# A change to a kernel

A Trainium2 kernel in raw Bass. Each change is traced through the code before it is run; then its result is given, and at the end why.

## The inputs

From the reference program:

~~~python
kernel_name = 'mk_recurrent_d2_jaxref_r8_fd8f37'
~~~

The reference program's inputs, by name, type and shape:

~~~text
L0_attn_x: float32 [4, 512, 512]
L0_attn_wq: float32 [512, 512]
L0_attn_wk: float32 [512, 128]
L0_attn_wv: float32 [512, 128]
L0_attn_wo: float32 [512, 512]
L0_ffn_W_gate: float32 [512, 8]
L0_ffn_b_gate: float32 [8]
L0_ffn_W_e: float32 [8, 512, 512]
L0_ffn_b_e: float32 [8, 512]
L1_attn_Lambda_ri: float32 [64, 2]
L1_attn_p_ri: float32 [64, 2]
L1_attn_q_ri: float32 [64, 2]
L1_attn_Vc_ri: float32 [64, 64, 2]
L1_attn_Ct_ri: float32 [1, 64, 2]
L1_attn_Bp: float32 [64, 1]
L1_attn_D: float32 [1]
L1_attn_log_step: float32 [1]
L1_ffn_weight: float32 [512, 512]
L1_ffn_weight_scale_inv: float32 [4, 4]
L1_ffn_bias: float32 [512]
~~~

## The kernel

This version passes the check below. Parts that the changes do not touch are left out, as marked.

~~~python
from contextlib import ExitStack
import numpy as np
import concourse.bass as bass
from concourse import mybir
from concourse.alu_op_type import AluOpType as ALU
ACT = mybir.ActivationFunctionType
AX = mybir.AxisListType
F32 = mybir.dt.float32
BF16 = mybir.dt.bfloat16
U32 = mybir.dt.uint32
F32R = mybir.dt.float32r
I32 = mybir.dt.int32
P = 128
NB, S, D = 4, 512, 512
KB = D // P
TPB = S // P
NT = NB * TPB
H, HD, KV = 32, 16, 8
R = H // KV
E, TOPK = 8, 2
NS = 64
MT = NT * TOPK + E - 1
MPB = -(-MT // NB)
EPS = 1e-5
NEG = -1.0e30
VW = 32
KVG = 2 * KV * HD + E
NQK = KB + 1
HALF = R // 2
BLOCKS = [(j, t) for j in range(TPB) for t in range(j, TPB)]
PAIRED = [((0, 0), (0, 1)), ((0, 2), (0, 3)), ((2, 2), (2, 3)), ((1, 1), (3, 3)), ((1, 2), (1, 3))]
# ... lines 32 to 41 stand in the diff
    token_tile = 0
    for kind in PLAN:
        units.append((kind, tile if kind == "x" else token_tile))
        tile, token_tile = tile + (kind == "x"), token_tile + (kind == "o")
    assert tile == MT
    work, at = {}, 0
    for b in range(NB):
        for h, counts in enumerate(QUARTERS[b]):
            for gap, n in enumerate(counts):
                work[b, h, gap] = [(*divmod(q, KB),) for q in range(at, at + n)]
                at += n
# ... lines 53 to 58 stand in the diff
def ended(b, h, *gaps):
# ... lines 60 to 67 stand in the diff
    return at
TURNS = turns()
# ... lines 70 to 77 stand in the diff
        stored.setdefault(divmod(q, 2), []).append(m)
        gathered.setdefault((q // 2, 0) if q > 1 and q % 2 else (max(q // 2 - 1, 0), 2), []).append(m)
    return gathered, stored, loaded
GATHERED, STORED, LOADED = rows_plan()
COLS = {}
_at = 0
for _name, _n in (("ident", P), ("half", 1), ("eps", 1), ("minus", 1), ("mask", S), ("tri", P), ("cos", TPB * 8), ("sin", TPB * 8), ("s4", 16),
                  ("lower", E * E), ("i128", NT), ("i128m", MT + 1), ("tile", MT), ("iota", P), ("tilenum", TOPK * NT), ("part", 1), ("sel", E), ("less", 1)):
    COLS[_name] = (_at, _at + _n)
    _at += _n
NCONST = _at
NFIRST = COLS["minus"][1]
def constants():
    c = np.zeros((P, NCONST), np.float32)
    def put(name, a):
        c[:, COLS[name][0]:COLS[name][1]] = np.asarray(a, np.float32).reshape(-1, COLS[name][1] - COLS[name][0])
    p = np.arange(P)
    put("ident", np.eye(P))
    put("mask", np.where(np.arange(S)[None, :] - (S - P) > p[:, None], NEG, 0.0))
    put("tri", p[:, None] < p[None, :])
    freq = (np.float32(1.0) / np.float32(10000.0) ** (np.arange(0, HD, 2, dtype=np.float32) / np.float32(HD))).astype(np.float32)
# ... lines 99 to 106 left out
    put("tile", np.arange(MT)[None, :])
    put("i128m", P * np.arange(MT + 1)[None, :])
# ... lines 109 to 147 left out
def build(nc, x_d, wq_d, wk_d, wv_d, wo_d, wg_d, bg_d, we_d, be_d, lam_d, p_d, q_d, vct_d, ct_d, bp_d, dd_d,
          step_d, wft_d, sc_d, bf_d, const_d, dft_d, out_d):
    ctx = ExitStack()
    with ctx:
# ... lines 152 to 155 left out
        def sem(name):
            return ctx.enter_context(nc.semaphore(name))
# ... lines 158 to 160 left out
        y_d = nc.dram_tensor("expert_rows", [MT * P, D], F32).ap()
        x_d2 = nc.dram_tensor("gathered_rows", [MT, P * D], F32).ap()
# ... lines 163 to 172 left out
        ident = const("ident")
# ... lines 174 to 192 left out
        slots_i = sb("slots_i", [P, MT], U32)
        eid_i = sb("eid_i", [1, MT], I32)
# ... lines 195 to 216 left out
        bank = [ps(f"bank{i}", [P, D])[:, :] for i in range(6)]
        bank67 = ps("bank67", [P, 2 * D])
        bank += [bank67[:, 0:D], bank67[:, D:2 * D]]
# ... lines 220 to 239 left out
        a_qt, a_qh, a_ql = sem("a_qt"), sem("a_qh"), sem("a_ql")
# ... lines 241 to 265 left out
        ps_t, ps_q, ps_kvg = bank[0:2], bank[2:4], bank[4:6]
# ... lines 267 to 296 left out
        eid_f = take([P, MT])
        compared = arena[:, RB_AT + 2 * NT * E:RB_AT + 2 * NT * E + MT * E]
        of_tile = take([P, TOPK * NT, 2, MT], BF16)
# ... lines 300 to 308 left out
        ahead_of, count_of = bank[4][:, 0:P], bank[4][:, P:P + E]
        of_slot = bank[4][:, 0:2 * MT]
# ... lines 311 to 320 left out
        def store_parts(e, b, half):
            e.wait_ge(a_ql, b * TPB + 2 * half + 2)
# ... lines 323 to 354 left out
        def dve_a(e, st):
# ... lines 356 to 408 left out
            def rotate(b, u, name, last=None):
# ... lines 410 to 412 left out
                for i, table in enumerate(("cos", "sin")):
                    o4 = rt[:, u % 2, i, off:off + w].rearrange("p (h c d) -> p h c d", h=heads, c=2)
                    tab = const(table)[:, u * 8:u * 8 + 8].unsqueeze(1).unsqueeze(1)
                    if last is not None and i == 1:
                        e.wait_ge(dve_steps, st.count())
                        v.tensor_tensor(o4, x4, tab.to_broadcast([P, heads, 2, 8]), ALU.mult).then_inc(last, 1)
# ... lines 419 to 422 left out
            def rope(b, u):
# ... lines 424 to 437 left out
                if (b, u) == (1, 3):
                    e.wait_ge(s4_b, 1)
                    v.tensor_copy(right_b[:, 0], bank[5][:, 3 * P:3 * P + 2 * NS].rearrange("p (n c) -> p n c", c=2)).then_inc(s4_be, 1)
# ... lines 441 to 443 left out
            def turned_low(b, u):
                e.wait_ge(a_qh, b * TPB + u + 1)
                high, low = (qk_parts[:, u // 2, c, :, (u % 2) * P:(u % 2 + 1) * P] for c in (0, 1))
                v.tensor_tensor(low, qk_turned, high.bitcast(F32), ALU.subtract).then_inc(a_ql, 1)
# ... lines 448 to 450 left out
            def sequence(b, more):
                for u in range(TPB):
                    if u == 3:
                        turned_low(b, 0)
                    elif due(b):
# ... lines 456 to 616 left out
        def dve_tap_parts(e):
            e.wait_ge(s4_parts, 1)
            nc.vector.tensor_copy(tap_parts, bank[5]).then_inc(s4_taken, 1)
        def dve_taps(e, st):
# ... lines 621 to 623 left out
            v.tensor_copy(taps[:, P:P + D], bank[5]).then_inc(dve_steps, st.one())
            e.wait_ge(dve_steps, st.count())
            v.tensor_tensor(taps[:, P:P + 1], taps[:, P:P + 1], d_c, ALU.add).then_inc(s4_row, 1)
        def pe_s4(e):
            t = nc.tensor
            e.wait_ge(s4_bw, 1)
            t.matmul(bank[5][:, 3 * P:3 * P + 2 * NS], bp_w[0:NS, :], vct[0:NS].rearrange("p n c -> p (n c)"), start=True, stop=True).then_inc(s4_b, 1)
        def pe_taps(e, c):
            t = nc.tensor
            if c == 0:
                e.wait_ge(s4_roots, 1)
                e.wait_ge(c_dft, 16 * 2 * KB)
                for part in range(2):
                    for k in range(KB):
                        i = t.matmul(bank[5][32 * k:32 * (k + 1), :], roots[:, part, k:k + 1].to_broadcast([P, 32]), dft[part][:, k, :],
                                     start=(part == 0), stop=(part == 1), skip_group_check=True)
                i.then_inc(s4_parts, 1)
            if c == 1:
                e.wait_ge(s4_taken, 1)
                t.matmul(bank[5], const("sel")[:, 0:1].to_broadcast([P, P]), tap_parts, start=True, stop=True).then_inc(s4_taps, 1)
# ... lines 644 to 712 left out
        def act_a(e):
            def normalise(b, u):
# ... lines 715 to 719 left out
                elif due(at := b * 16):
# ... lines 721 to 723 left out
            def high_parts(w, parts_of_w, blocks):
                for k in blocks:
                    nc.scalar.copy(parts_of_w[0][:, k, :], w[:, k, :]).then_inc(a_high, 1)
            def lift(b, u):
# ... lines 728 to 730 left out
                nc.scalar.copy(xh[:, u % 2].rearrange("p k t -> p (k t)"), turned_x(b, u)[:, :]).then_inc(a_xt[u % 2], 1)
            def value_columns(b, u):
                e.wait_ge(a_rope[u % 2], nth(b, u))
                nc.scalar.copy(v_tok[:, b, u, :], ps_kvg[u % 2][:, KV * HD:2 * KV * HD]).then_inc(a_v, 1)
            def turned_high(b, u):
# ... lines 736 to 739 left out
                nc.scalar.copy(high, qk_turned).then_inc(a_qh, 1)
            def behind(b, u, n, stage):
                if u >= n:
                    stage(b, u - n)
                elif due(b):
                    stage(b - 1, u - n + TPB)
            def sequence(b, more):
                for u in range(TPB):
# ... lines 748 to 758 left out
                    elif (b, u) == (NB - 1, 1):
                        load_expert(e, NB)
                    elif (b, u) == (NB - 2, 1):
                        load_expert(e, NB + 1)
                    elif due(b) and b < NB - 1 and u == 3:
                        load_expert(e, b + 1)
                    if (b, u) == (1, 0):
                        e.wait_ge(a_rest, 32)
                        nc.scalar.copy(tri_b[:, :], const("tri")).then_inc(a_cast, 1)
                        nc.scalar.copy(number_b[:, :], const("tilenum")).then_inc(a_cast, 1)
                    if (b, u) == (1, 1):
                        e.wait_ge(s4_load, 128)
                        nc.scalar.activation(bp_w[0:NS, :], ident[0:NS, :], ACT.Identity, bias=bp_c[0:NS, :], scale=0.0).then_inc(s4_bw, 1)
                        nc.scalar.activation(inv_step, log_step, ACT.Exp, scale=-1.0).then_inc(s4_step, 1)
                    if (b, u) == (1, 2):
                        nc.scalar.copy(sel_e[:, :, :], const("sel").unsqueeze(2).to_broadcast([P, E, P])).then_inc(a_cast, 1)
            normalise(0, 0)
            e.wait_ge(a_wq[0], 32)
            high_parts(wq, wq_parts, (0, 1))
            lift(0, 0)
            e.wait_ge(a_wq[1], 32)
            high_parts(wq, wq_parts, (2, 3))
            normalise(0, 1)
            e.wait_ge(a_w, 48)
            high_parts(wkvg, wkvg_parts, range(KB))
            for b in range(NB):
                sequence(b, b + 1 < NB)
            value_columns(NB - 1, TPB - 1)
            for par in range(2):
                e.wait_ge(a_add[par], 4 * NT // 2)
            e.wait_ge(r_chosen, NB)
            act_places(e)
            for n in range(4):
                exps(e, 0, 0, n)
            turned_high(NB - 1, 2)
            for n in range(4, 8):
                exps(e, 0, 0, n)
# ... lines 796 to 802 stand in the diff
        def pe_a(e):
            t = nc.tensor
            e.wait_ge(a_ones, 1)
            keep_awake(18, bank[7])
            e.wait_ge(a_load, 16)
            def turn(b, u):
                e.wait_ge(a_xn[u % 2], nth(b, u))
                if due(at := nth(b, u) - 1):
                    e.wait_ge(a_xl[u % 2], at)
                for k in range(KB):
                    i = t.transpose(turned_x(b, u)[:, k * P:(k + 1) * P], xn[:, u % 2, k * P:(k + 1) * P], ident)
                i.then_inc(a_tr[u % 2], 1)
            def turn_qk(b, u):
                e.wait_ge(a_add[u % 2], 4 * nth(b, u))
                if due(at := b * TPB + u):
                    e.wait_ge(a_ql, at)
                for k in range(NQK):
                    i = t.transpose(qk_turned[:, k, :], qk_tok[:, u % 2, k * P:(k + 1) * P], ident)
                i.then_inc(a_qt, 1)
            def sequence(b, more):
                for u in range(TPB):
                    if (b, u) in one_bank:
# ... lines 825 to 834 left out
                    for w, out, n, signal, first_block in reversed(both) if (b, u) == LAST else both:
# ... lines 836 to 846 left out
                        if signal is a_q:
# ... lines 848 to 851 left out
                            elif due(b):
# ... lines 853 to 858 left out
            keep_awake(6, bank[7])
            for b in range(NB):
                sequence(b, b + 1 < NB)
            pe_route(e)
            keep_awake(14, bank[2])
            scores(e, (0,), (0, 1), (), None)
            for par in range(2):
                e.wait_ge(a_rope[par], NT // 2)
            e.wait_ge(a_v, NT)
            scores(e, (1,), (0, 1), (0, 1), (0, 0))
            keep_awake(28, bank[0])
            pe_back(e)
            scores(e, (2, 3), (0, 1), (2, 3), (0, 0))
            turn_qk(NB - 1, 2)
            scores(e, (4, 5), (0, 1), (4, 5), (0, 0))
            e.wait_ge(r_slot_rows, 1)
            keep_awake(8, bank[4])
            turn_qk(NB - 1, 3)
            scores(e, (6, 7), (0, 1), (6, 7, 8, 9), (0, 0))
            values(e, 0, 0, ORDER[0])
            scores(e, (8,), (0, 1), (), None)
# ... lines 880 to 891 stand in the diff
                v.tensor_tensor(out, a, b, op).then_inc(dve_steps, st.one())
                e.wait_ge(dve_steps, st.count())
            def total(out, a):
                v.tensor_reduce(out, a, AX.X, ALU.add).then_inc(dve_steps, st.one())
                e.wait_ge(dve_steps, st.count())
            e.wait_ge(r_count, 1)
            ahead = ahead_of.rearrange("p (n e) -> p n e", e=E)
            counts = count_of
            cmp = compared[:, 0:E * NT].rearrange("p (e i) -> p e i", e=E)
            tt(cmp, counts.unsqueeze(2).to_broadcast([P, E, NT]), const("i128").unsqueeze(1).to_broadcast([P, E, NT]), ALU.is_gt)
            total(tiles_of, cmp)
            lower = compared[:, 0:E * E].rearrange("p (e j) -> p e j", e=E)
            tt(lower, tiles_of.unsqueeze(1).to_broadcast([P, E, E]), const("lower").rearrange("p (e j) -> p e j", e=E), ALU.mult)
            total(end_b, lower)
            v.tensor_tensor(end_a, end_b, tiles_of, ALU.add).then_inc(dve_steps, st.one())
            v.scalar_tensor_tensor(out=pos, in0=end_b.unsqueeze(1).to_broadcast([P, NT, E]), scalar=float(P), in1=ahead,
                                   op0=ALU.mult, op1=ALU.add).then_inc(dve_steps, st.one())
            e.wait_ge(dve_steps, st.count())
            tt(picks, picks, pos.unsqueeze(1).to_broadcast([P, TOPK, NT, E]), ALU.mult)
            total(slot_f, picks)
            v.tensor_copy(slots[:, :, :], slot_f).then_inc(dve_steps, st.one())
# ... lines 913 to 918 left out
        def dve_tiles(e, st):
            v = nc.vector
            e.wait_ge(a_cast, 3)
            shape = [P, TOPK * NT, MT]
            v.tensor_tensor(of_tile[:, :, 0, :], slot_q.rearrange("p k n -> p (k n)").unsqueeze(2).to_broadcast(shape),
                            const("i128m")[:, 0:MT].unsqueeze(1).to_broadcast(shape), ALU.is_equal).then_inc(dve_steps, st.one())
# ... lines 925 to 941 left out
        def dve_tokens(e, st):
            v = nc.vector
            e.wait_ge(r_back, 1)
            v.tensor_scalar(eid_f, of_slot[:, MT:2 * MT], float(P), None, ALU.mult).then_inc(dve_steps, st.one())
            e.wait_ge(dve_steps, st.count())
            v.tensor_tensor(eid_f, eid_f, of_slot[:, 0:MT], ALU.add).then_inc(r_tokens, 1)
# ... lines 948 to 951 left out
        def dve_experts(e, st):
# ... lines 953 to 955 left out
            v.tensor_tensor(cmp, end_a.unsqueeze(1).to_broadcast([P, MT, E]), const("tile").unsqueeze(2).to_broadcast([P, MT, E]), ALU.is_le)\
# ... lines 957 to 963 left out
        def pe_route(e):
# ... lines 965 to 969 left out
            t.matmul(ahead_of, tri_b[:, :], chosen_b.rearrange("p t e -> p (t e)"), start=True, stop=False, skip_group_check=True)
            for n in range(NT):
                i = t.matmul(bank[4][:, (n + 1) * E:(NT + 1) * E], ones_b[:, :], chosen_b[:, n].unsqueeze(1).to_broadcast([P, NT - n, E]),
                             start=False, stop=(n == NT - 1), skip_group_check=True)
# ... lines 974 to 995 left out
        xr = [s_tok[:, NB - 1, u] for u in (1, 2, 3)]
        xg = [take([P, D])]
        xgt = take([P, 2, D])
# ... lines 999 to 1007 left out
        xg += [be_f]
        left_b = take([P, 2, NS, 2])
        right_b = take([P, 2, NS, 2])
        lam_b = take([P, NS, 2])
        num_t = w_proj[:, KB * D + 12 * NS:KB * D + 16 * NS].rearrange("p (l r n) -> p l r n", l=2, r=2)
        num = toep[:, :].rearrange("p (c l r n) -> p c l r n", c=2, l=2, r=2)
        den_r, den_i, den_a, den_b = (take([P, NS]) for _ in range(4))
        big = [w_proj[:, KB * D + i * 4 * NS:KB * D + (i + 1) * 4 * NS].rearrange("p (a n) -> p a n", n=NS) for i in range(3)]
        tap_parts = w_proj[:, KB * D:KB * D + D]
        col = take([P, 8])
        part_sum = take([P, 2, 4])
        sums = take([P, 2, KB, 4])
        hx = take([P, 6, KB, 2])
        w_r, w_i, sq = (take([P, KB]) for _ in range(3))
        b_init = sem("b_init")
        b_first = sem("b_first")
        b_ld = sems("b_ld", 4)
        b_wo = sem("b_wo")
        b_v = sem("b_v")
        b_tm, b_me, b_mr = sem("b_tm"), sem("b_me"), sem("b_mr")
        b_s1, b_m, b_mx = sem("b_s1"), sem("b_m"), sem("b_mx")
        b_s2, b_e, b_sel, b_pv = sem("b_s2"), sem("b_e"), sem("b_sel"), sem("b_pv")
# ... lines 1030 to 1035 stand in the diff
        NLD = 2 * 3 * 2
        SELECT_AFTER = [max(n for n in range(NJ) if (j, j) in PAIRED[n // 2]) + 1 for j in range(TPB)]
        VALUES_AFTER = [max(n for n in range(NJ) for t in range(j, TPB) if (j, t) in PAIRED[n // 2]) + 1 for j in range(TPB)]
        VALUES_OF = [max(ORDER.index(j) for j, _ in pair) + 1 for pair in PAIRED]
        S1_BANK = (bank[0], bank[1], bank[5])
        S2_BANK = (bank[2], bank[3], bank[6])
        PROJECT_BANK = (7, 1, 6, 3)
        m_be = sem("m_be")
        def nth_of(per, b, h, k):
            return b * (NG * per) + (h * per + k)
        def next_group(b, h, n):
            return b + (h + n) // NG, (h + n) % NG
        def s1_bank(b, h, n):
            return S1_BANK[1 if (b, h) == (0, 0) else nth_of(NJ, b, h, n) % 3]
        def s2_bank(b, h, n):
            return S2_BANK[n % 2 if (b, h) == (0, 0) else nth_of(NJ, b, h, n) % 3]
        def load_first(e):
            e.wait_ge(b_init, 4)
            for half in range(2):
                e.wait_ge(a_ps[half], 16)
            q_rows = qk_d[0][:, 0:R * HD, :].rearrange("c (s i r) t -> c s i (r t)", s=2, r=HALF)
            k_rows = qk_d[0][:, D:D + 2 * HD, :].rearrange("c (g i) t -> c i g t", g=2)
# ... lines 1058 to 1062 left out
        def load_stack(e, b, h):
# ... lines 1064 to 1076 left out
            keys, queries, loaded = kt[:, h // 2 % 2, h % 2], qt[:, h // 2 % 2, h % 2], b_ld[h % 4]
            k_rows = qk_d[b][:, D + HD * h:D + HD * (h + 1), :]
            q_rows = qk_d[b][:, R * HD * h:R * HD * (h + 1), :].rearrange("c (s i r) t -> c s i (r t)", s=2, r=HALF)
            for s in range(2):
                for piece, (of_q, of_k) in enumerate(((0, 0), (0, 1), (1, 0))):
                    at = 64 * s + HD * piece
                    if b or h > 1:
                        e.dma_start(keys[at:at + HD].bitcast(F32), k_rows[of_k]).then_inc(loaded, 16)
                    e.dma_start(queries[at:at + HD].bitcast(F32).rearrange("i r t -> i (r t)"), q_rows[of_q, s]).then_inc(loaded, 16)
        def maximum_rows(e, b, h, s):
            e.wait_ge(b_me, nth_of(1, b, h, 1))
            at = 64 * s + ROWS
            e.dma_start(qt[at:at + 2, h // 2 % 2, h % 2].bitcast(F32), m_rows[64 * s:64 * s + 2 * HALF * TPB].bitcast(F32)).then_inc(b_mr, 16)
        def pool_b(e, st):
            g = nc.gpsimd
            def values(b):
                if due(at := nth_of(4, b, 0, 0)):
                    e.wait_ge(b_pv, at)
                e.wait_ge(a_v, (b + 1) * TPB)
                alone(e)
                g.tensor_copy(vb[:, :, :, 0:HD], v_tok[:, b].rearrange("p t (h d) -> p t h d", h=KV)).then_inc(b_v, 1)
            def select(b, h, j):
                e.wait_ge(b_e, nth_of(NJ, b, h, SELECT_AFTER[j]))
                alone(e)
                diag = pt[:, :, BLOCKS.index((j, j))]
# ... lines 1102 to 1109 stand in the diff
                    e.wait_ge(r_slot_rows, 1)
                alone(e)
                e.indirect_dma_start(xr[m % 3], None, xn_d, bass.IndirectOffsetOnAxis(ap=slots_i[:, m:m + 1], axis=0)).then_inc(m_x[m % 3], 16)
            def go(b):
                for h in range(NG):
                    if h == 0 and b > 0:
                        values(b)
                    select(b, h, 0)
                    next_gather(b, h, 0)
                    if (b, h) == (NB - 1, NG - 1):
                        for u in range(2):
                            rows(e, 0, u)
                    select(b, h, 2)
                    select(b, h, 3)
                    select(b, h, 1)
                    next_gather(b, h, 2)
            def next_gather(b, h, slot):
                for m in GATHERED.get((b * NG + h, slot), ()):
                    gather(m)
            values(0)
            for b in range(NB):
# ... lines 1131 to 1136 left out
        def turned_at(b, h):
            return bank[(0, 1)[h] if b * NG + h < 2 else 4][:, 0:P]
        def maxima(e, b, h, n):
            v = nc.vector
            s, kind = first_half(b, h, n)
# ... lines 1142 to 1145 left out
            at, heads = 0, (0, 1) if kind == 4 else (kind % 2,) * 2
            queries = QUERIES_OF[kind]
# ... lines 1148 to 1167 left out
        def dve_b(e, st):
            v = nc.vector
            def rows_of(b, h):
                e.wait_ge(b_pv, nth_of(4, b, h, 4))
                if due(at := nth_of(1, b, h, 0)):
                    e.wait_ge(b_on, at)
                v.transpose(oe.rearrange("p q c -> p (q c)"), bank[4]).then_inc(b_o, 1)
            def normalise(b, h):
                e.wait_ge(b_o, nth_of(1, b, h, 1))
                v.reciprocal(rsum, oe[:, :, HD]).then_inc(dve_steps, st.one())
                if h % 2 == 0 and due(at := b * PAIRS + h // 2):
                    e.wait_ge(b_o2, at)
                e.wait_ge(dve_steps, st.count())
                v.tensor_tensor(o2[:, :, h % 2 * HD:(h % 2 + 1) * HD], oe[:, :, 0:HD], rsum.unsqueeze(2).to_broadcast([P, QB, HD]), ALU.mult)\
                    .then_inc(b_on, 1)
            def pair_rows(b, i):
                e.wait_ge(b_on, nth_of(1, b, 2 * i, 2))
                if due(at := (b - 1 if i == 0 else b) * TPB):
                    e.wait_ge(b_p, at)
                v.transpose(ot[:, (b * PAIRS + i) % (PAIRS + 1)].rearrange("p t f -> p (t f)"), o2.rearrange("p q c -> p (q c)")).then_inc(b_o2, 1)
            def divided(b, h):
                normalise(b, h)
                if h % 2:
                    pair_rows(b, h // 2)
            def finish(b, h):
# ... lines 1193 to 1201 stand in the diff
                for h in range(1 if b == 0 else 0, NG):
                    following = next_group(b, h, 1) if b * NG + h + 1 < NB * NG else None
                    after = next_group(b, h, 2) if b * NG + h + 2 < NB * NG else None
                    if following:
                        for n in (3, 4, 5, 6):
                            maxima(e, *following, n)
                    done, later = next_group(b, h, -1), h > 0 and following
                    rows_of(*done)
                    if not later:
                        divided(*done)
                    if following:
                        for n in (7, 8, 9):
                            maxima(e, *following, n)
                        maxima_columns(e, *following)
                    if later:
                        normalise(*done)
                    if following:
                        maxima_rows(e, st, *following)
                    if later and done[1] % 2:
                        pair_rows(done[0], done[1] // 2)
                    for m in TURNS.get((b, h, 0), ()):
# ... lines 1223 to 1236 left out
                        numerators(e, st, h - 2)
                    for m in TURNS.get((b, h, 1), ()):
                        expert_x(m)
            for b in range(NB):
                go(b)
            st.close()
        def projected(e, b, u, from_bank=7):
            e.wait_ge(b_p, b * TPB + (u + 1))
            nc.scalar.copy(s_tok[:, b, u, :], bank[from_bank]).then_inc(b_s, 1)
        def exps(e, b, h, n):
            s, i = n % 2, n // 2
            e.wait_ge(b_s2, nth_of(NJ, b, h, n + 1))
            if due(at := nth_of(4, b, h, VALUES_OF[i] - 4)):
                e.wait_ge(b_pv, at)
            first, second = (BLOCKS.index(block) for block in PAIRED[i])
            nc.scalar.activation(pt[:, s, first:second + 1:second - first].rearrange("p c r q -> p c (r q)"),
                         s2_bank(b, h, n).rearrange("p (c x) -> p c x", c=2), ACT.Exp, scale=HD ** -0.5).then_inc(b_e, 1)
        def act_b(e):
            a = nc.scalar
            def expert_y(m):
                e.wait_ge(m_y, m + 1)
# ... lines 1258 to 1263 stand in the diff
                        expert_y(n)
                    else:
                        projected(e, n // TPB, n % TPB)
            def go(b):
                for h in range(1 if b == 0 else 0, NG):
                    following = next_group(b, h, 1) if b * NG + h + 1 < NB * NG else None
                    for n in (0, 1, 2, 3):
                        exps(e, b, h, n)
                    results(b, h, 0)
                    for n in (4, 5, 6):
# ... lines 1274 to 1281 stand in the diff
                    for n in (8, 9):
                        exps(e, b, h, n)
                    results(b, h, 2, 3)
            for b in range(NB):
                go(b)
                if b == 0:
                    for half in range(2):
                        e.wait_ge(a_ps[half], 16 * NB)
            for u in range(2):
                gate(e, 0, u)
        def scores(e, of_first, g1, of_second, g2):
            for n in range(max(len(of_first), len(of_second))):
                if g1 is not None and n < len(of_first):
                    scores_1(e, *g1, of_first[n])
                if g2 is not None and n < len(of_second):
                    scores_2(e, *g2, of_second[n])
        def scores_1(e, b, h, n):
            t = nc.tensor
            s, kind = first_half(b, h, n)
            alone_in_bank = (b, h) == (0, 0)
            if n == 0 and alone_in_bank:
                e.wait_ge(b_first, 16 * NLD)
            elif n == 0:
# ... lines 1305 to 1309 left out
            elif due(at := nth_of(NJ, b, h, n if alone_in_bank else n - 2)):
# ... lines 1311 to 1313 left out
            r, queries = None if kind == 4 else kind % 2, QUERIES_OF[kind]
            at = 0
            for x, q in enumerate(queries):
                w = P * (q + 1)
                i = t.matmul(s1_bank(b, h, n)[:, at:at + w], stack[rows, x if r is None else r, q * P:w],
                             kt[rows, h // 2 % 2, h % 2, 0:w], start=(x == 0), stop=True, skip_group_check=True)
                at += w
            i.then_inc(b_s1, 1)
        def scores_2(e, b, h, n):
# ... lines 1323 to 1326 left out
            if (b, h) == (0, 1) and n == 0:
                e.wait_ge(a_ql, NT)
                e.wait_ge(b_e, NJ)
            elif due(at := nth_of(NJ, b, h, n - (1 if (b, h) == (0, 0) else 2))):
# ... lines 1331 to 1340 left out
            else:
                for x, (j, q) in enumerate(pair):
                    i = t.matmul(to[:, x * HALF * P:(x + 1) * HALF * P], keys(j), queries[:, q],
                                 start=(x == 0), stop=True, skip_group_check=True)
            i.then_inc(b_s2, 1)
        def turn_maxima(e, b, h):
# ... lines 1347 to 1350 left out
            t.transpose(turned_at(b, h), m_cols.rearrange("p s c x -> p (s c x)"), ident).then_inc(b_tm, 1)
        def values(e, b, h, j):
# ... lines 1353 to 1359 left out
                if h == 0:
                    e.wait_ge(b_v, b + 1)
            e.wait_ge(b_e, nth_of(NJ, b, h, VALUES_AFTER[j]))
            e.wait_ge(b_sel, nth_of(4, b, h, ORDER.index(j) + 1))
            at = BLOCKS.index((j, j))
            for r in range(R):
                i = nc.tensor.matmul(bank[4][VW * r:VW * (r + 1), j * P:], vb[:, j, h, :], pt[:, r // HALF, at:at + TPB - j, r % HALF, :],
                             start=(j == ORDER[0]), stop=(j == ORDER[-1]), skip_group_check=True)
            i.then_inc(b_pv, 1)
        def pe_b(e):
            t = nc.tensor
            def expert_of(tile):
                ex[tile] = e.value_load(eid_i[0:1, tile:tile + 1], min_val=0, max_val=E - 1)
            def bank_free(n):
                if n > 0:
                    kind, done = UNITS[n - 1]
                    e.wait_ge(m_ye if kind == "x" else b_s, done + 1)
            def expert(m, k):
                if k == 0:
                    if m == 0:
                        e.wait_ge(r_slot_rows, 1)
# ... lines 1381 to 1389 stand in the diff
                if k == KB - 1:
                    i.then_inc(m_y, 1)
            def project(b, u, k, to=7):
                if u == 0 and k == 0:
                    e.wait_ge(b_wo, 16 * 2 * R)
                e.wait_ge(b_o2, b * PAIRS + k + 1)
                i = t.matmul(bank[to], ot[:, (b * PAIRS + k) % (PAIRS + 1), u, :], wo[:, k, :], start=(k == 0), stop=(k == KB - 1))
                if k == KB - 1:
                    i.then_inc(b_p, 1)
            def quarters(b, h, gap, first=0, end=None):
                for n, k in WORK[b, h, gap][first:end]:
                    kind, at = UNITS[n]
                    if k == 0:
                        bank_free(n)
                    if kind == "x":
                        expert(at, k)
                    else:
                        project(at // TPB, at % TPB, k)
            ex = {}
            def go(b):
                for h in range(1 if b == 0 else 0, NG if b < NB - 1 else NG - 1):
# ... lines 1411 to 1413 left out
                    quarters(b, h, 0)
                    scores(e, (7, 8, 9), following, (4, 5, 6), (b, h))
                    quarters(b, h, 1, 0, TURN_AFTER)
                    turn_maxima(e, *following)
                    quarters(b, h, 1, TURN_AFTER)
                    scores(e, (0, 1, 2), after, (7, 8, 9), (b, h))
                    quarters(b, h, 2)
                    for j in ORDER:
                        values(e, b, h, j)
                    quarters(b, h, 3)
            def last_group(b, h):
                taken = (0, 0), (0, 1), (0, 2), (1, 0), (1, 1), (1, 2), (2, 0), (2, 1), (2, 2), (3, 0), (3, 1), (3, 2)
                def fill(first, end):
                    for u, k in taken[first:end]:
                        if (u, k) == (0, 0):
                            e.wait_ge(m_ye, MT)
                        if (u, k) == (1, 0):
                            e.wait_ge(b_me, NB * NG)
                        if (u, k) == (2, 0):
                            e.wait_ge(b_e, NB * NG * NJ)
                        project(b, u, k, PROJECT_BANK[u])
                e.wait_ge(b_m, NB * NG * NJ)
                fill(0, 2)
                scores(e, (), None, (0, 1, 2), (b, h))
                fill(2, 3)
                scores(e, (), None, (3, 4), (b, h))
                pe_taps(e, 0)
                scores(e, (), None, (5, 6, 7), (b, h))
                values(e, b, h, ORDER[0])
                fill(3, 4)
                scores(e, (), None, (8, 9), (b, h))
                pe_taps(e, 1)
                fill(4, 5)
                values(e, b, h, ORDER[1])
                fill(5, 6)
                values(e, b, h, ORDER[2])
# ... lines 1450 to 1455 stand in the diff
            return project
# ... lines 1457 to 1466 stand in the diff
                    e.wait_ge(m_x[m % 3], 16 * (m // 3 + 1))
                    e.dma_start(x_quarters[m], xr[m % 3].rearrange("p (c f) -> p c f", c=KB)).then_inc(m_xs[m % 3], 16)
            def stores(b, h, *gaps):
                for kind, m in ended(b, h, *gaps):
                    if kind == "x":
                        e.wait_ge(m_ye, m + 1)
                        e.dma_start(y_t[m], yo[:, m % 2, :]).then_inc(m_st[m % 2], 16)
            def go(b):
                for h in range(NG):
# ... lines 1476 to 1483 stand in the diff
                    transform(b, h)
                    if (b, h) in STORES:
                        store_parts(e, NB - 1, STORES.index((b, h)))
                    if (b, h) in WEIGHTS:
                        out_weights(WEIGHTS.index((b, h)))
            STORES, WEIGHTS = [(0, 2), (0, 4)], [(0, 1), (0, 3), (0, 5), (0, 6)]
            TABLE = {1: (0,), 2: (1,), 3: (2,), 4: (3, 4), 5: (5, 6), 6: (7,)}
            def transform(b, h):
                for n in TABLE.get(h, ()) if b == NB - 1 else ():
                    if n == 0:
                        e.wait_ge(b_v, NB)
                        for half in range(2):
                            e.wait_ge(a_ps[half], 16 * NB)
# ... lines 1497 to 1503 stand in the diff
                    at = VW * r + HD * g
                    e.dma_start(wo[at:at + HD], wo_d.rearrange("(k g r d) n -> g r d k n", g=2, r=R, d=HD)[g, r]).then_inc(b_wo, 16)
            for s in range(2):
                maximum_rows(e, 0, 0, s)
            for par in range(2):
                e.wait_ge(a_kvg[par], NT // 2)
            for x in (E - 2, E - 1):
                load_expert(e, x)
            for h in (2, 3):
                load_stack(e, 0, h)
            for b in range(NB):
                go(b)
        w_lin, c_x, c_g_o = w_e[:, 0], w_e[:, 1], w_e[:, 7]
        c_y = w_e[:, 2:4].rearrange("p e (t k) d -> p (e t) k d", k=TOPK)
        dft = [v_tok.rearrange("p b u n -> p (b u n)").rearrange("p (k n) -> p k n", k=KB), s_tok[:, NB - 1]]
        c_xn = w_e[:, 6, 0:2]
        c_g, c_o = c_g_o[:, 0:2], c_g_o[:, 2:4]
        c_xh = parts("c_xh", [P, 2, KB, P], "arena", 0)
        c_xl = parts("c_xl", [P, 2, KB, P], "arena", 2 * D)
        w_high = parts("w_high", [P, KB, D], "arena", OT_END)
        w_low = parts("w_low", [P, KB, D], "w_e", 0)
# ... lines 1525 to 1544 left out
        def sp_c(e):
            e.wait_ge(m_y, MT)
# ... lines 1547 to 1555 left out
            def go(b, more):
                for u in range(TPB):
# ... lines 1558 to 1562 left out
                    elif due(b):
# ... lines 1564 to 1572 left out
        def rows(e, b, u):
            if not due(b) and not due(u):
                e.wait_ge(m_y, MT)
                for par in range(2):
                    e.wait_ge(m_st[par], 16 * ((MT + 1 - par) // 2))
# ... lines 1578 to 1654 left out
        def dve_scaled_high(e):
            v = nc.vector
            for par in range(2):
                e.wait_ge(m_st[par], 16 * ((MT + 1 - par) // 2))
# ... lines 1659 to 1666 left out
        def dve_c(e, st):
# ... lines 1668 to 1676 left out
            def low(b, u):
# ... lines 1678 to 1680 left out
                v.tensor_tensor(c_xl[:, u % 2].rearrange("p k t -> p (k t)"), bank[u % 2][:, :],
                                c_xh[:, u % 2].rearrange("p k t -> p (k t)").bitcast(F32), ALU.subtract).then_inc(c_lo[u % 2], 1)
            def bias(b, u):
# ... lines 1684 to 1686 left out
                v.tensor_tensor(c_g[:, u % 2, :], bank[2 + u % 2][:, :], c_bias, ALU.add).then_inc(c_pre[u % 2], 1)
            def product(b, u):
# ... lines 1689 to 1692 left out
                elif due(at := 16 * b):
                    e.wait_ge(c_out[u + 2], at)
                v.tensor_tensor(c_o[:, u % 2, :], bank[4 + u % 2][:, :], c_g[:, u % 2, :], ALU.mult).then_inc(c_prod[u % 2], 1)
            def go(b, more):
                for u in range(TPB):
# ... lines 1698 to 1711 left out
                    elif due(b):
# ... lines 1713 to 1738 left out
        def act_c(e):
# ... lines 1740 to 1756 left out
            def lift(b, u):
# ... lines 1758 to 1760 left out
                a.copy(c_xh[:, u % 2].rearrange("p k t -> p (k t)"), bank[u % 2][:, :]).then_inc(c_te[u % 2], 1)
            for u in range(2):
                projected(e, NB - 1, u, PROJECT_BANK[u])
# ... lines 1764 to 1767 left out
            for u in (2, 3):
                projected(e, NB - 1, u, PROJECT_BANK[u])
# ... lines 1770 to 1774 left out
        def pe_c(e, project):
            t = nc.tensor
            e.wait_ge(m_ye, MT)
            e.wait_ge(b_m, NB * NG * NJ)
            e.wait_ge(b_e, NB * NG * NJ)
            def turn(b, u):
# ... lines 1781 to 1783 left out
                for k in range(KB):
                    i = t.transpose(bank[u % 2][:, k * P:(k + 1) * P], c_xn[:, u % 2, k * P:(k + 1) * P], ident)
                i.then_inc(c_tr[u % 2], 1)
            def work(b, u):
# ... lines 1788 to 1791 left out
                for k in range(KB):
                    for n, (x, part) in enumerate(passes):
                        i = t.matmul(bank[2 + u % 2][:, :], x[:, u % 2, k, :], (w_high, w_low)[part][:, k, :],
                                     start=(k + n == 0), stop=(k + n == KB + 1))
                i.then_inc(c_lin[u % 2], 1)
                for k in range(KB):
                    for n, (x, part) in enumerate(passes):
                        i = t.matmul(bank[4 + u % 2][:, k * P:], x[:, u % 2, k, :],
                                     (toep_high, toep_low)[part][:, 0:D - k * P],
                                     start=(k + n == 0), stop=(k + n == KB + 1), skip_group_check=True)
                i.then_inc(c_conv[u % 2], 1)
            def go(b, more):
                for u in range(TPB):
                    if u + 1 < TPB or more:
                        turn(b + (u + 1) // TPB, (u + 1) % TPB)
                    if due(b) or due(u):
                        work(b, u)
# ... lines 1809 to 1814 left out
            work(0, 0)
# ... lines 1816 to 1851 left out
def kernel(**inputs):
# ... lines 1853 to 1856 left out
    given += list(zip(("constants", "dft"), constants()))
    arrays = {f"in_{n}": a for n, a in given}
    args = [nc.dram_tensor(f"in_{n}", a.shape, mybir.dt.from_np(a.dtype), kind="ExternalInput").ap() for n, a in given]
    out = nc.dram_tensor("out", (NB, S, D), F32, kind="ExternalOutput").ap()
    build(nc, *args, out)
    return run_bass_kernel_spmd(nc, [arrays], core_ids=[0]).results[0]["out"]
~~~

## The check

Each version is built for the chip and then run in the instruction-level simulator with its race detector on. The run must end, and the outputs must be finite and agree with the reference within bounds. A version can fail by a data race, a semaphore race, a deadlock, NaN or inf, wrong values, a read of memory that it has not written, or a refusal by the build. The simulator fills memory that was never written with NaN and refuses most reads of bytes that still belong to an earlier tile. The race detector takes semaphore waits and drains, with what follows from them, as order. Queue order serves between TensorE's matmuls and transposes, except in the row-tile case below; on another engine it does not order a compute instruction's write after an earlier compute instruction's read, whatever the distance. It also counts as data races, when nothing orders them, two engines on one PSUM bank and 32-partition quadrant, reads included; two matmuls from different row tiles of one tiling mode into one bank and quadrant; and two Pool instructions in which different Q7 cores both read or both write the same 16 partitions, the cores being counted from each operand's start partition. A wait on an engine's compute instruction covers its earlier compute instructions. Most reads of SBUF or PSUM bytes last written under another tensor's name are refused, padding included.

## Change 1, to the kernel above

~~~diff
--- before.py
+++ after.py
@@ -32,10 +32,11 @@
 ORDER = [0, 2, 3, 1]
 GAPS = 4
 TURN_AFTER = 3
-PLAN = "x" * 12 + ("ooxoo" + "x" * 9) * 2 + "ooxoo" + "x" * 6
+BY_PE = 2
+PLAN = "x" * 14 + ("ooxoo" + "x" * 9) * 2 + "ooxoo" + "x" * 4
 BACK, EIGHT, FRONT, SIX = (2, 2, 2, 0), (2, 4, 2, 0), (2, 3, 1, 0), (2, 2, 2, 0)
 NONE = (0,) * GAPS
-SIZES = [NONE, (0, 0, 2, 2)] + [BACK, EIGHT, EIGHT, FRONT] * 6 + [SIX, SIX] + [BACK, EIGHT, FRONT, NONE]
+SIZES = [(0, 0, 0, 1), (3, 3, 5, 0)] + [BACK, EIGHT, EIGHT, FRONT, BACK, EIGHT, SIX, FRONT] * 3 + [SIX, SIX] + [BACK, SIX, FRONT, NONE]
 QUARTERS = [SIZES[KV * b:KV * (b + 1)] for b in range(NB)]
 def schedule():
     units, tile = [], 0
@@ -53,6 +54,8 @@
     assert at == KB * len(units)
     return units, work
 UNITS, WORK = schedule()
+def stores_of(m):
+    return m // 3 + 1 - (m % 3 < BY_PE)
 def times_of(k):
     return {UNITS[n][1]: GAPS * (b * KV + h) + gap for (b, h, gap), quarters in WORK.items() for n, q in quarters
             if q == k and UNITS[n][0] == "x"}
@@ -60,8 +63,8 @@
     return [UNITS[n] for gap in gaps for n, k in WORK[b, h, gap] if k == KB - 1]
 def turns():
     first, last, at = times_of(0), times_of(KB - 1), {}
-    for m in range(MT):
-        free = last[m - 2] if m > 1 else GAPS
+    for m in range(BY_PE, MT):
+        free = last[m - 2]
         slots = [t for t in range(free, first[m]) if t % GAPS in (1, 2)]
         t = max([t for t in slots if t < first[m] - 1] or slots)
         at.setdefault((t // (GAPS * KV), t // GAPS % KV, t % GAPS - 1), []).append(m)
@@ -70,8 +73,14 @@
 def rows_plan():
     gathered, stored, loaded = {}, {}, {}
     places = {m: (b * KV + h, slot) for (b, h, slot), tiles in TURNS.items() for m in tiles}
-    for m in range(MT):
-        g, slot = places[m - 2] if m > 1 else (0, 1)
+    gathered[0, 0] = list(range(BY_PE))
+    for m in range(BY_PE, MT):
+        if m == BY_PE:
+            gathered[0, 0].append(m)
+            stored.setdefault((0, 1), []).append(m)
+            loaded.setdefault((0, 2), []).append(m)
+            continue
+        g, slot = places.get(m - 2, (0, 1))
         q = 2 * g + 1 if slot == 0 else 2 * (g + 1)
         loaded.setdefault(divmod(q, 2), []).append(m)
         q -= 2 if m > 3 else 1
@@ -796,7 +805,8 @@
             turned_high(NB - 1, 3)
             for n in (8, 9):
                 exps(e, 0, 0, n)
-            maximum_rows(e, 0, 1, 1)
+            for m in range(BY_PE):
+                copy_tile(e, m)
         def keep_awake(n, to):
             for _ in range(n):
                 nc.tensor.matmul(to, ones_b[:, :], ones_b[:, :].unsqueeze(1).to_broadcast([P, KB, P]), start=True, stop=True, skip_group_check=True)
@@ -880,12 +890,27 @@
             values(e, 0, 0, ORDER[1])
             scores(e, (9,), (0, 1), (), None)
             e.wait_ge(b_e, NJ)
-            keep_awake(9, bank[2])
+            turn_tile(e, 0)
+            keep_awake(6, bank[2])
             turn_maxima(e, 0, 1)
+            turn_tile(e, 1)
             for j in ORDER[2:]:
                 values(e, 0, 0, j)
             scores(e, (0, 1, 2), (0, 2), (), None)
-            keep_awake(6, bank[2])
+        def turn_tile(e, m):
+            e.wait_ge(m_x[m], 16)
+            if m > 0:
+                e.wait_ge(m_pt, m)
+            for k in range(KB):
+                for c in range(KB):
+                    at = P * c + 32 * k
+                    i = nc.tensor.matmul(bank[7][32 * c:32 * (c + 1), k * P:(k + 1) * P], xr[m][:, at:at + 32], ident,
+                                         start=(k == 0), stop=True, skip_group_check=True)
+            i.then_inc(m_px, 1)
+        def copy_tile(e, m):
+            e.wait_ge(m_px, m + 1)
+            nc.scalar.copy(xgt[:, m].rearrange("p (k t r) -> p k t r", k=KB, t=KB), bank[7].rearrange("p (k r t) -> p k t r", k=KB, t=KB))\
+                .then_inc(m_pt, 1)
         def dve_slots(e, st):
             v = nc.vector
             def tt(out, a, b, op):
@@ -1030,6 +1055,7 @@
         b_o, b_on, b_o2 = sem("b_o"), sem("b_on"), sem("b_o2")
         b_p, b_s = sem("b_p"), sem("b_s")
         m_xt, m_y, m_ye = sem("m_xt"), sem("m_y"), sem("m_ye")
+        m_px, m_pt = sem("m_px"), sem("m_pt")
         m_x, m_xs, m_xl, m_st = sems("m_x", 3), sems("m_xs", 3), sems("m_xl", 2), sems("m_st", 2)
         NJ = len(BLOCKS)
         ROWS = 3 * HD
@@ -1102,8 +1128,10 @@
                 g.affine_select(out=diag, in_=diag, compare_op=ALU.is_ge, fill=0.0, base=0,
                                 pattern=[[0, 2], [0, HALF], [1, P]], channel_multiplier=-1).then_inc(b_sel, 1)
             def gather(m):
-                if m > 2:
-                    e.wait_ge(m_xs[m % 3], 16 * (m // 3))
+                if 3 <= m < 3 + BY_PE:
+                    e.wait_ge(m_px, m - 2)
+                elif m > 2:
+                    e.wait_ge(m_xs[m % 3], 16 * stores_of(m - 3))
                 if m < 2:
                     for u in range(TPB):
                         e.wait_ge(a_store[u], 16 * NB)
@@ -1193,9 +1221,8 @@
                 rows_of(b, h)
                 divided(b, h)
             def expert_x(m):
-                e.wait_ge(m_xl[m % 2], 16 * (m // 2 + 1))
-                if m > 1:
-                    e.wait_ge(m_y, m - 1)
+                e.wait_ge(m_xl[m % 2], 16 * ((m - BY_PE) // 2 + 1))
+                e.wait_ge(m_y, m - 1)
                 v.transpose(xgt[:, m % 2].rearrange("p (c t r) -> p t c r", t=KB, c=KB), xg[m % 2].rearrange("p (t c k) -> p t c k", t=KB, c=KB))\
                     .then_inc(m_xt, 1)
             def go(b):
@@ -1258,6 +1285,12 @@
                 if m > 1:
                     e.wait_ge(m_st[m % 2], 16 * (m // 2))
                 a.activation(yo[:, m % 2, :], bank[7], ACT.Relu).then_inc(m_ye, 1)
+            def finished(work):
+                for kind, n in [UNITS[n] for n, k in work if k == KB - 1]:
+                    if kind == "x":
+                        expert_y(n)
+                    else:
+                        projected(e, n // TPB, n % TPB)
             def results(b, h, *gaps):
                 for kind, n in ended(b, h, *gaps):
                     if kind == "x":
@@ -1274,8 +1307,11 @@
                         exps(e, b, h, n)
                     early = len(WORK[b, h, 1]) > TURN_AFTER
                     if following and early:
+                        finished(WORK[b, h, 1][:TURN_AFTER])
                         maximum_rows(e, *following, 1)
-                    results(b, h, 1)
+                        finished(WORK[b, h, 1][TURN_AFTER:])
+                    else:
+                        results(b, h, 1)
                     exps(e, b, h, 7)
                     if following and not early:
                         maximum_rows(e, *following, 1)
@@ -1381,9 +1417,11 @@
                         e.wait_ge(r_eid, 1)
                         e.wait_ge(e_load, 16 * KB * E)
                         e.wait_ge(m_be, 9)
+                        e.wait_ge(m_pt, BY_PE)
                         expert_of(0)
                     t.matmul(bank[7], sel_e[:, ex[m], :], be3[:, :], start=True, stop=False)
-                    e.wait_ge(m_xt, m + 1)
+                    if m >= BY_PE:
+                        e.wait_ge(m_xt, m + 1 - BY_PE)
                 i = t.matmul(bank[7], xgt[:, m % 2, k * P:(k + 1) * P], w_e[:, ex[m], k, :], start=False, stop=(k == KB - 1))
                 if k == 2 and m + 1 < MT:
                     expert_of(m + 1)
@@ -1450,6 +1488,7 @@
                 fill(6, 7)
                 values(e, b, h, ORDER[3])
                 fill(7, 12)
+            quarters(0, 0, 3)
             for b in range(NB):
                 go(b)
             last_group(NB - 1, NG - 1)
@@ -1457,10 +1496,10 @@
         def sp_b(e):
             def shuffles(b, h, place):
                 for m in LOADED.get((b * NG + h, place), ()):
-                    e.wait_ge(m_xs[m % 3], 16 * (m // 3 + 1))
-                    if m > 1:
-                        e.wait_ge(m_xt, m - 1)
-                    if m == 1:
+                    e.wait_ge(m_xs[m % 3], 16 * stores_of(m))
+                    if m > BY_PE + 1:
+                        e.wait_ge(m_xt, m - 1 - BY_PE)
+                    if m == BY_PE + 1:
                         e.wait_ge(m_be, 9)
                     e.dma_start(xg[m % 2], x_rows[m]).then_inc(m_xl[m % 2], 16)
                 for m in STORED.get((b * NG + h, place), ()):
@@ -1476,8 +1515,11 @@
                     shuffles(b, h, 0)
                     if b * NG + h + 1 < NB * NG:
                         maximum_rows(e, *next_group(b, h, 1), 0)
+                        if (b, h) == (0, 0):
+                            maximum_rows(e, 0, 1, 1)
                     stores(b, h, 0, 1)
                     shuffles(b, h, 1)
+                    shuffles(b, h, 2)
                     if b * NG + h + 4 < NB * NG:
                         load_stack(e, *next_group(b, h, 4))
                     stores(b, h, 2, 3)
@@ -1497,7 +1539,7 @@
                     c, k = divmod(n, KB)
                     if n == KB + 1:
                         for m in range(MT - 3, MT):
-                            e.wait_ge(m_xs[m % 3], 16 * (m // 3 + 1))
+                            e.wait_ge(m_xs[m % 3], 16 * stores_of(m))
                     e.dma_start(dft[c][:, k, :], dft_d[c, k * P:(k + 1) * P]).then_inc(c_dft, 16)
             def out_weights(r):
                 for g in range(2):
~~~

### Trace

1. Hunks in order.
- PLAN and SIZES change, and BY_PE=2 is added.
- `stores_of` is added. TURNS starts at tile 2.
- `rows_plan` places tiles 0, 1 and 2 by hand.
- ACT loses `maximum_rows(e, 0, 1, 1)` and gains `copy_tile` (bank[7] to xgt).
- PE gains `turn_tile` (xr, ident to bank[7]).
- Semaphores m_px and m_pt are new.
- `gather`, `expert_x`, `expert` and `shuffles` get new counts.
- ACT gap 1 results are split around `maximum_rows`.
- PE runs `quarters(0, 0, 3)` before `go`.
- SP takes the moved maximum_rows and gains `shuffles(b, h, 2)`.

2. Does the schedule add up? MT = 32+7 = 39. PLAN has 14+10+10+1+4 = 39 x and 12 o, so 51 units and 204 quarters. SIZES has 2+24+2+4 = 32 entries. Their sum is 1+11+3*54+12+18 = 204. Both asserts hold.

3. TURNS by hand.
- Group 0 gap 3 has q0. Group 1 has q1-3, q4-6, q7-11. Group 2 has 12,13 | 14,15 | 16,17.
- Tile 2: last[0]=4, first=6, so t=5 and place (0,1,0).
- Tile 3: range(6,8) gives t=6, place (0,1,1).
- Tile 4: range(6,10) holds 6 and 9, and only 6 is below 9, so also (0,1,1).
- Tile 5 gives 10, tile 6 gives 13.
- An empty list would need q-5 in gap 0 and q in gap 1, that is an EIGHT starting at q = 3 mod 4. All later groups start even, so `max` never sees an empty list.

4. Rows plan.
- gathered[0,0]=[0,1,2]; tile 2 is stored at (0,1) and loaded at (0,2).
- Tile 3: default (0,1), q=2, loaded (1,0), stored (0,1), gathered (0,2).
- Tile 4: place (1,0), loaded (1,1), stored (0,1), gathered (0,2).
- Tiles 5 and 6: loaded (2,0), stored (1,0), gathered (0,2).
- Tile 8: gathered (2,0), stored (2,1), loaded (3,1).

5. Can Pool and SP block each other? Pool gathers 3 and 4 after m_px 1 and 2. Gather 5 waits m_xs[2]>=16, which SP's store 2 gives before SP waits on gather 3. Gather 6 waits m_xs[0]>=16, stores_of(3)=1, from store 3. SP's `maximum_rows` at (0,0) needs b_me 2, reached through turn_maxima(0,1); of the gathers' data PE before that needs only gather 0, and Pool's `select(0,0,0)` and `select(0,0,2)`, which PE also needs, wait only for ACT. No cycle is found.

6. Semaphore counts.
- stores_of: slots 0 and 1 lose one store each, slot 2 none; tile 36 gives 12, tile 38 gives 13.
- m_xl for tiles 2, 3, 4: 16, 16, 32.
- m_xt: expert 2 waits 1, load 4 waits 1.
- The DVE writes xgt[:,0] for tile 2 after m_y>=1, and tile 0's matmuls come after `wait_ge(m_pt, BY_PE)`, so ACT's copy, PE's reads and the DVE's write are ordered. Tile 3 does the same with m_y>=2.

7. Group 1 progress. PE q4 needs m_ye 1, which ACT gives in results gap 0. Tile 2 at q8 needs m_ye 2, given in results(2,3), after exps 8 and 9 whose scores PE issued before gap 2. expert_y(2) needs m_st[0]>=16, the store of tile 0 in SP's stores(0,1). The DVE sits in expert_x(4) until m_y 3 and load 4, and SP reaches load 4 after tile 0's store. Each wait has a producer that is not behind it.

8. `turn_tile` legality. The stationary operand is xr[m][:, at:at+32], K=128 and M=32; the moving operand is ident, N=128; the output sits at partition 32c. That is four column tiles with one row tile. `start=(k == 0)` fires once per quadrant c. By the Trainium skill's PSUM page, that clears the quadrant's bits over the whole bank, and columns of k=1..3 then overwrite. The values are copied through an identity.

9. Layout. Bank 7 at partition 32c+i, column k*128+s holds feature 128c+32k+i of slot s. The copy takes s=4r+t to column 32t+r. The DVE path puts xg[32q+r, t*128+c*32+k] at [32q+k, c*128+t*32+r]. With quarter q of slot 4r+t on partition 32q+r, these agree. The definitions of x_quarters and x_rows are left out, but the printed split `p (c f)` fits.

10. Bank 7 before turn_tile(0). Is a reader still active? bank67 is likely home to qk_turned, whose 640 columns need two banks. ACT's turned_high(3,3) precedes exps 8 and 9, and PE waits `b_e, NJ`; that read is closed. The DVE's turned_low(NB-1,3) reads there too. PE's explicit `a_ql, NT` comes only at scores_2 of (0,1). Before turn_tile(0), `scores(e, (9,), (0, 1)...)` appears to wait for maxima through n=6, so the read is covered only if the DVE does turned_low before those. The DVE tail is left out, so this stays open.

11. Between the two turns, m_pt>=1 holds PE until ACT has read bank 7. The first expert matmul follows m_pt>=2. `keep_awake(6, bank[2])` comes after b_e NJ, as the nine before did.

12. Earlier first uses. expert(0) now waits r_eid, e_load and m_be 9 ahead of go(0). If m_be came from DVE or ACT work inside group 1, PE would hang; its producers are left out. xg[1]=be_f is first loaded for tile 3 behind m_be 9. xg[0] is loaded at (0,2) and xgt written by ACT; the bytes they overlay are left out.

13. The moved maximum_rows still waits b_me and adds 16 to b_mr, so the total is unchanged. The split in ACT gap 1 lets expert_y of the first three quarters run before the b_me wait, as PE's order needs.

14. Projections. Unit 14 starts at q56 in group 8 gap 1, after batch 0. pair_rows(3,1) in group 28 needs b_p 12: unit 46 ends at q187, group 28 gap 0, ahead of the scores the DVE needs first. pair_rows(1,1) and (2,1) find q75 and q131 done in groups 11 and 19.

15. Weighing. Printed counts, slots and layouts all close. The riskiest new access is turn_tile's write into bank 7 against the DVE's last turned_low. It is closed for ACT by `e.wait_ge(b_e, NJ)`, and for the DVE only through unseen order. The second risk is the earlier m_be wait. The forecast is a pass, with a data race as the main alternative.

Verdict before the run: it passes the check (chance of passing: 63 in 100).

### Result

The version failed with a data race.

~~~text
PsumBankConflict: PSUM bank conflict (core 0): PE WRITE(bank67) and the earlier DVE READ(bank67) both use PSUM bank 7, partitions 0-31, and nothing orders them: the earlier instruction is DVE instruction #262 and engine PE is only synchronized with DVE instructions through #261.
Prior Instruction I-1633 : DVE TensorTensor wait:S[a_qh]>=16 out=[dt.float32r@qk_parts_49_set+3968:[[5120, 128], [256, 5], [1, 128]]] in=[dt.float32@bank67_set:[[1024, 128], [1, 640]], dt.float32@qk_parts_49_set+2688:[[5120, 128], [256, 5], [1, 128]]] op=AluOpType.subtract  update:S[a_ql]++1
Current Instruction I-7320 :  PE Matmult wait:S[m_x0]>=16 out=[dt.float32@bank67_set+512:[[1024, 32], [1, 128]]] in=[dt.float32@cst_set:[[1180, 128], [1, 128]], dt.float32@s_tok_set+6656:[[8192, 128], [1, 32]]] start_tensor_calc=True stop_tensor_calc=True tile_size=(128, 32) tile_position=(0, 0) 
~~~

## Trying a fix

Step 10 left this open: DVE #262, the `a_ql` subtract waiting `a_qh` >= 16, is `turned_low(NB - 1, 3)` reading bank 7, while `turn_tile(e, 0)` writes it with PE synchronized only through #261. PE needs `a_ql` at `NT` = 16 before that first turn.

~~~diff
--- before.py
+++ after.py
@@ -891,4 +891,5 @@
             scores(e, (9,), (0, 1), (), None)
             e.wait_ge(b_e, NJ)
+            e.wait_ge(a_ql, NT)
             turn_tile(e, 0)
             keep_awake(6, bank[2])
~~~

The sixteenth `a_ql` increment comes from the named read, so the wait orders it before both turns. PE already observes #261, and `turned_high(NB - 1, 3)` precedes `exps` 8 and 9, which `b_e` at `NJ` covers, so #262 can finish without PE and no deadlock should arise. No count changes. The remaining risk is a fault hidden behind this one: bytes under `xgt` or `xg`, or the earlier `m_be` wait. A pass is somewhat likelier. Chance of passing: 66 in 100.

The patched version passed the check.

The run bears out the missing `a_ql` order and that the wait does not deadlock; the patched version was not run on a chip. It cures the fault. The only overlap given up is the first turn beginning before the last subtract ends, which was the race itself. Nothing of the change is taken back. The bytes under `xgt` and `xg`, and the earlier `m_be` wait, which the forecast feared, brought no fault in the check.

## Why change 1 failed

The deciding rule is in the Trainium skill's PSUM page: two engines on one bank and quadrant at once raise `PSUM_COLLISION`, and colliding reads mostly get wrong data.

Before the change, `e.wait_ge(a_ql, NT)` in `scores_2` for (0, 1), n == 0, likely stood ahead of the first expert matmul, whose quarters began only in gap 2 of group 1. The new wait also covers the expert write that `quarters(0, 0, 3)` moved up.

On a chip the result could go wrong when the two overlap, or by an overwrite ahead of the read (not run).

The trace in hindsight. Step 10 found the reader and the writer, then left the pair open on the hope that `scores(e, (9,), (0, 1)...)` implied the DVE's last `turned_low`, and step 15 called the read closed for the DVE through that "unseen order" and forecast a pass. That was false: the message shows PE synchronized with the DVE only through #261.

No printed line supplied that order. `turn_qk(NB - 1, 3)` waits for `a_ql` 15 only; `b_e` is incremented by ACT, `m_x` by the gather. The change moved a writer in front of the explicit wait for `NT` without adding one. A crossed guard with no printed replacement deserved a data race as the forecast.

Step 12 looked at hangs and overlaid bytes for the early expert and did not ask about the same DVE read for its bank 7 write, which also moved up.

The second risk that step 15 named, the earlier `e.wait_ge(m_be, 9)`, is in the patched version too and caused no hang. The sums in steps 2, 3, 6 and 14 recount correctly.

To carry over. When a change moves an engine's first access to a PSUM bank earlier, list the last reads and writes of that bank and quadrant on every other engine, including those of a tensor that spans two banks. Check that semaphore waits, with what follows from them, order each before the new access; the wait that guarded the old first access may now come after the new one.
